# Attention score pipeline: the hand-over of the two-bank PSUM score buffers s1 and s2 between TensorE, VectorE and ScalarE, with the semaphore counts that depend on it

A Trainium2 kernel in raw Bass, reviewed for correctness before it was run.

## The reference

~~~python
import numpy as np
import jax
import jax.numpy as jnp
def _softmax(x, axis=-1):
    return jax.nn.softmax(x, axis=axis)
def _gelu(x):
    return jax.nn.gelu(x, approximate=True)
def _silu(x):
    return jax.nn.silu(x)
def _sigmoid(x):
    return jax.nn.sigmoid(x)
def _layernorm(x, axis=-1, eps=1e-05):
    m = jnp.mean(x, axis=axis, keepdims=True)
    v = jnp.var(x, axis=axis, keepdims=True)
    return (x - m) / jnp.sqrt(v + eps)
def _scatter_add(tgt, idx, src, axis=0):
    return tgt.at[idx].add(src)
def _segment_sum(src, seg, n):
    return jax.ops.segment_sum(src, seg, n)
kernel_name = 'mk_seq_preln_d1_jaxref_r8_44b17c'
def setup_inputs(seed: int=0):
    np.random.seed(seed)
    _w = jnp.asarray
    def _L0_attn_setup():
        import jax, jax.numpy as jnp
        import numpy as np
        B, S, D, H = (2, 256, 128, 16)
        HD = D // H
        key = jax.random.key(seed)
        ks = jax.random.split(key, 5)
        scale = 1.0 / np.sqrt(D)
        x = jax.random.normal(ks[0], (B, S, D), dtype=jnp.float32)
        W_Q = jax.random.uniform(ks[1], (D, D), jnp.float32, -scale, scale)
        W_K = jax.random.uniform(ks[2], (D, D), jnp.float32, -scale, scale)
        W_V = jax.random.uniform(ks[3], (D, D), jnp.float32, -scale, scale)
        W_O = jax.random.uniform(ks[4], (D, D), jnp.float32, -scale, scale)
        return {'x': x, 'W_Q': W_Q, 'W_K': W_K, 'W_V': W_V, 'W_O': W_O}
    _L0_attn_in = _L0_attn_setup()
    def _L0_ffn_setup():
        import jax, jax.numpy as jnp
        import numpy as np
        E = 8
        K = 2
        key = jax.random.key(seed)
        ks = jax.random.split(key, 6)
        B, S, D, F = (4, 256, 128, 512)
        s_d = 1.0 / np.sqrt(D).astype(np.float32)
        s_f = 1.0 / np.sqrt(F).astype(np.float32)
        return {'x': jax.random.normal(ks[0], (B, S, D), jnp.float32), 'ln_w': jnp.ones((D,), jnp.float32), 'Wg': jax.random.normal(ks[1], (D, E), jnp.float32) * s_d, 'bg': jnp.zeros((E,), jnp.float32), 'W1a': jax.random.normal(ks[2], (E, D, F), jnp.float32) * s_d, 'b1a': jnp.zeros((E, F), jnp.float32), 'W1b': jax.random.normal(ks[3], (E, D, F), jnp.float32) * s_d, 'b1b': jnp.zeros((E, F), jnp.float32), 'W2': jax.random.normal(ks[4], (E, F, D), jnp.float32) * s_f, 'b2': jnp.zeros((E, D), jnp.float32)}
    _L0_ffn_in = _L0_ffn_setup()
    _d = {'L0_attn_x': _L0_attn_in['x'], 'L0_attn_W_Q': _L0_attn_in['W_Q'], 'L0_attn_W_K': _L0_attn_in['W_K'], 'L0_attn_W_V': _L0_attn_in['W_V'], 'L0_attn_W_O': _L0_attn_in['W_O'], 'L0_ffn_ln_w': _L0_ffn_in['ln_w'], 'L0_ffn_Wg': _L0_ffn_in['Wg'], 'L0_ffn_bg': _L0_ffn_in['bg'], 'L0_ffn_W1a': _L0_ffn_in['W1a'], 'L0_ffn_b1a': _L0_ffn_in['b1a'], 'L0_ffn_W1b': _L0_ffn_in['W1b'], 'L0_ffn_b1b': _L0_ffn_in['b1b'], 'L0_ffn_W2': _L0_ffn_in['W2'], 'L0_ffn_b2': _L0_ffn_in['b2']}
    _x0 = _d['L0_attn_x']
    _d['L0_attn_x'] = jax.random.normal(jax.random.fold_in(jax.random.key(seed), 1), (32, 256, 128), dtype=_x0.dtype)
    del _x0
    return _d
def reference(L0_attn_x, L0_attn_W_Q, L0_attn_W_K, L0_attn_W_V, L0_attn_W_O, L0_ffn_ln_w, L0_ffn_Wg, L0_ffn_bg, L0_ffn_W1a, L0_ffn_b1a, L0_ffn_W1b, L0_ffn_b1b, L0_ffn_W2, L0_ffn_b2):
    def _L0_attn_ref(x, W_Q, W_K, W_V, W_O):
        import jax, jax.numpy as jnp
        import numpy as np
        B, S, D, H = (2, 256, 128, 16)
        HD = D // H
        b, s, d = x.shape
        Q = (x @ W_Q.T).reshape(b, s, H, HD).transpose(0, 2, 1, 3)
        K = (x @ W_K.T).reshape(b, s, H, HD).transpose(0, 2, 1, 3)
        V = (x @ W_V.T).reshape(b, s, H, HD).transpose(0, 2, 1, 3)
        attn = jnp.einsum('bhqd,bhkd->bhqk', Q, K) / jnp.sqrt(jnp.float32(HD))
        slopes = 1.0 / (2.0 ** 8) ** ((jnp.arange(H, dtype=jnp.float32) + 1) / H)
        pos = jnp.arange(s)
        rel = jnp.minimum(pos[None, :] - pos[:, None], 0).astype(jnp.float32)
        bias = slopes[:, None, None] * rel[None, :, :]
        causal = pos[None, :] <= pos[:, None]
        attn = jnp.where(causal[None, None], attn + bias[None], -jnp.inf)
        attn = jax.nn.softmax(attn, axis=-1)
        out = jnp.einsum('bhqk,bhkd->bhqd', attn, V)
        out = out.transpose(0, 2, 1, 3).reshape(b, s, d)
        return out @ W_O.T
    def _L0_ffn_ref(x, ln_w, Wg, bg, W1a, b1a, W1b, b1b, W2, b2):
        import jax, jax.numpy as jnp
        import numpy as np
        E = 8
        K = 2
        B, S, D = x.shape
        eps = jnp.finfo(x.dtype).eps
        xn = x * jax.lax.rsqrt(jnp.mean(x * x, axis=-1, keepdims=True) + eps) * ln_w
        logits = xn @ Wg + bg
        vals, idx = jax.lax.top_k(logits, K)
        topk_w = jax.nn.softmax(vals, axis=-1)
        we = jnp.sum(jax.nn.one_hot(idx, E, dtype=x.dtype) * topk_w[..., None], axis=-2)
        T = B * S
        xf = xn.reshape(T, D)
        wef = we.reshape(T, E).T
        def step(acc, params):
            W1a_e, b1a_e, W1b_e, b1b_e, W2_e, b2_e, w_e = params
            a = xf @ W1a_e + b1a_e
            b = xf @ W1b_e + b1b_e
            y = jax.nn.silu(a) * b @ W2_e + b2_e
            return (acc + w_e[:, None] * y, None)
        out0 = jnp.zeros_like(xf)
        out, _ = jax.lax.scan(step, out0, (W1a, b1a, W1b, b1b, W2, b2, wef))
        return out.reshape(B, S, D)
    x = L0_attn_x
    x = x + _L0_attn_ref(_layernorm(x, axis=-1), L0_attn_W_Q, L0_attn_W_K, L0_attn_W_V, L0_attn_W_O)
    x = x + _L0_ffn_ref(_layernorm(x, axis=-1), L0_ffn_ln_w, L0_ffn_Wg, L0_ffn_bg, L0_ffn_W1a, L0_ffn_b1a, L0_ffn_W1b, L0_ffn_b1b, L0_ffn_W2, L0_ffn_b2)
    return x
_drawn_inputs = setup_inputs
def setup_inputs(seed=0):
    import zlib
    import numpy as np
    out = dict(_drawn_inputs(seed))
    spreads = {'L0_ffn_ln_w': (1.0, 0.2),
     'L0_ffn_bg': (0.0, 0.1),
     'L0_ffn_b1a': (0.0, 0.1),
     'L0_ffn_b1b': (0.0, 0.1),
     'L0_ffn_b2': (0.0, 0.1)}
    factors = {}
    for name, (base, spread) in spreads.items():
        noise = np.random.default_rng([zlib.crc32(name.encode()), seed]).standard_normal(out[name].shape)
        drawn = base * np.exp(spread * noise) if base else spread * noise
        out[name] = jnp.asarray(drawn.astype(out[name].dtype))
    for name, factor in factors.items():
        out[name] = (out[name] * factor).astype(out[name].dtype)
    return out
~~~

## The kernel before

This version passed the check below.

Parts that the change does not touch are left out, as marked.

~~~python
import concourse.bass as bass
from concourse import mybir
from contextlib import ExitStack
def build_program(nc, x_in, wq_in, wk_in, wv_in, wo_in, const_f32, const_bf16, ln_w_in, wg_in, bg_in, w1a_in, b1_in,
                  w1b_in, w2_in, b2_in, route_f32, route_bf16, empty_in, result_rows_in, out):
    fp32 = mybir.dt.float32
    fp32r = mybir.dt.float32r
    bf16 = mybir.dt.bfloat16
    i32, u32 = mybir.dt.int32, mybir.dt.uint32
    ALU = mybir.AluOpType
    ACT = mybir.ActivationFunctionType
    AX = mybir.AxisListType
    P = 128
    NB, S, D = x_in.shape
    H, HD = 16, 8
    NT = S // P
    NC, NG = 4, 4
    TILES = NB * NT
    EPS = 1e-5
    RMS_EPS = 2.0 ** -23
    E, _, F = w1a_in.shape
    FC = F // P
    CHUNK = 4 * P
    SLOT_TILES = 2 * TILES * P // CHUNK + E - 1
    REGION = TILES * P // CHUNK + 1
    EMPTY_TILES = SLOT_TILES - 2 * TILES * P // CHUNK
    RT = 2 * NT
    QT = 4
    END_LINKS = 17
    QUADS = TILES // QT
    ROW = D + 4
    QK_SCALE = float(HD) ** -0.5
    ctx = ExitStack()
    with ctx:
        def sb(name, shape, dt):
            return ctx.enter_context(nc.sbuf_tensor(name, shape, dt))
        def sem(name):
            return ctx.enter_context(nc.semaphore(name))
# ... lines 39 to 43 left out
        xs_dram = nc.dram_tensor("expert_inputs", [(E * REGION + EMPTY_TILES) * CHUNK, ROW], fp32, kind="Internal").ap()
        ys_dram = nc.dram_tensor("expert_outputs", [2 * TILES * P + (EMPTY_TILES + E) * CHUNK, D], fp32, kind="Internal").ap()
# ... lines 46 to 64 left out
        with ExitStack() as part_a:
            def sba(name, shape, dt):
                return part_a.enter_context(nc.sbuf_tensor(name, shape, dt))
# ... lines 68 to 89 left out
            va = sba("va", [P, 2, NT, H, 32], fp32)
            negmax = sba("negmax", [P, NT, 2, NG], fp32)
            parts = sba("parts", [P, NT, 2, NG, 2], fp32r)
            maxT = sba("maxT", [8, 2, 2 * S], fp32r)
            pk0 = sba("pk0", [P, 2, NG, S], fp32)
            pk1 = sba("pk1", [P, 2, 2, NG, P], fp32)
            oT = sba("oT", [P, 2, NC, S], fp32)
            rden = sba("rden", [P, NT, H], fp32)
# ... lines 98 to 152 left out
            s1 = part_a.enter_context(nc.psum_tensor("s1", [P, 2, 512], fp32))
            s2 = part_a.enter_context(nc.psum_tensor("s2", [P, 2, 512], fp32))
            X = [part_a.enter_context(nc.psum_tensor(f"x{i}", [P, 512], fp32)) for i in range(4)]
# ... lines 156 to 177 left out
            split_done = sem("split_done")
            s1_ps = sem("s1_ps")
            max_ready = sem("max_ready")
            maxT_ps = sem("maxT_ps")
            max_hi = sem("max_hi")
            maxT_ready = sem("maxT_ready")
            max_placed = [sem(f"max_placed{p}") for p in range(2)]
            s2_ps = sem("s2_ps")
            exp_ready = sem("exp_ready")
            pv_ps = sem("pv_ps")
            oT_ready = sem("oT_ready")
# ... lines 189 to 195 left out
            FIRST, LAST = -2, NB + 4
            STEADY = 6
            HALVES = 2 * NB
            def schedule(eng, iteration):
# ... lines 200 to 204 left out
                with eng.Fori(STEADY, NB - 4, 2) as i:
                    for h in range(2):
                        iteration(i, h, even=True)
                    for h in range(2):
                        iteration(i + 1, h, even=False)
# ... lines 210 to 213 left out
            def cap(value, limit):
                return min(value, limit) if isinstance(value, int) else value
            def as_rows(buffer):
                return buffer[:, 0:RT * 2 * ROW].rearrange("p (t a r) -> p t a r", t=RT, a=2)
            last_rows = (as_rows(pk0[:, :, :, :].rearrange("p c g s -> p (c g s)")),
                         as_rows(pk1[:, :, :, :, :].rearrange("p a c g s -> p (a c g s)")))
            def rows_and_slots(i):
                if isinstance(i, int) and i >= NB:
# ... lines 222 to 231 left out
            def _(sp):
# ... lines 233 to 249 left out
                load_x(2, NB - 2, rest_loaded)
                for ab, src in enumerate((w1a_in, w1b_in)):
                    sp.dma_start(w1[:, :, ab, :], src.rearrange("e p f -> p e f")).then_inc(experts_loaded, 16)
                sp.dma_start(b1[:, :, :], b1_in).then_inc(experts_loaded, 16)
                sp.dma_start(xs_dram[E * REGION * CHUNK:, :], empty_in[E * CHUNK:, :]).then_inc(empty_filled, 16)
                def iteration(i, h, even):
                    n, p = i + h, 1 - h
                    if within(n):
                        g = 2 * i + 1 + h
                        buf = (0 if even else 1) if h == 0 else (1 if even else 0)
                        sp.wait_ge(qm_ready, g + 1)
                        sp.wait_ge(maxT_ready, g + 1)
                        for head in range(NG):
                            row = 32 * head + 28
                            sp.dma_start(qm[buf][row:row + 2, 2 * p:2 * p + 2, head, :].bitcast(fp32),
                                         maxT[2 * head:2 * head + 2, p, :].rearrange("a (c s) -> a c s", c=2).bitcast(fp32)
                                         ).then_inc(max_placed[p], 16)
                schedule(sp, iteration)
                sp.wait_ge(routed, 1)
                tails = nc.values_load_multi_w_load_instructions(tail_row[0:1, :], [sp.engine], min_val=0,
                                                                 max_val=E * REGION * CHUNK - CHUNK)[1]
                for e in range(E):
                    sp.dma_start(xs_dram[bass.ds(tails[e], CHUNK), :], empty_in[e * CHUNK:(e + 1) * CHUNK, :]).then_inc(tails_filled, 16)
            @block.gpsimd
            def _(pool):
                def zero(buf):
                    return nc.gpsimd.memset(buf.bitcast(fp32), 0.0)
                def inverse_deviation(n):
                    pool.wait_ge(stats_ready, n + 1)
                    pool.sem_inc(turn_p, 1)
                    nc.gpsimd.tensor_scalar(var_eps[:, :], mean_var[:, :, 1], 1.0, EPS, ALU.mult,
                                            ALU.add).then_inc(var_ready, 1)
                    pool.wait_ge(var_ready, n + 1)
                    nc.gpsimd.tensor_tensor(rstd[:, :], var_eps[:, :], minus_half.to_broadcast([P, NT]),
                                            ALU.pow).then_inc(rstd_ready, 1)
                def masked_queries(i, h, even):
                    g = 2 * i + 2 + h
                    buf = 1 if even else 0
                    pool.wait_ge(stack_q, g + 1)
                    wait(pool, s2_ps, 3 * (g - 3))
                    pool.wait_ge(rstd_ready, cap(i + 3, NB))
                    if picks_at(i, even):
                        if h == 0:
                            pool.wait_ge(scale_ready, i - 2)
                            wait(pool, scattered, 64 * (i - 4))
                    if sends_at(i, even) and h == 1:
                        pool.wait_ge(scattered, 64 * (i - 4))
                    pool.sem_inc(turn_p, 1)
                    for head in range(NG):
                        last = nc.gpsimd.tensor_scalar(qm[buf][32 * head:32 * head + 32, 2 * h:2 * h + 2, head, :],
                                                       qs[32 * head:32 * head + 32, 2 * h:2 * h + 2, :].bitcast(fp32), 1.0,
                                                       0.0, ALU.mult, ALU.add)
                    last.then_inc(qm_ready, 1)
                def scale_group(i):
                    links = [0]
                    def link(instruction):
                        links[0] += 1
                        instruction.then_inc(dev_chain, 2)
                        pool.wait_ge(dev_chain, 6 * (i - 4) + 2 * links[0])
                    tt = nc.gpsimd.tensor_tensor
                    half = minus_half.to_broadcast([P, RT])
                    pool.wait_ge(mv_saved, i - 2)
                    wait(pool, xf_ready, i - 4)
                    pool.sem_inc(turn_p, 1)
                    link(nc.gpsimd.tensor_scalar(dev[0][:, :], var_now[:, :], 1.0, EPS, ALU.mult, ALU.add))
                    link(tt(dev[1][:, :], dev[0][:, :], half, ALU.pow))
                    link(tt(dev[2][:, :], dev[1][:, :], dev[1][:, :], ALU.mult))
                    link(tt(dev[3][:, :], dev[2][:, :], var_now[:, :], ALU.mult))
                    pool.sem_inc(turn_p, 1)
                    link(nc.gpsimd.tensor_scalar(dev[4][:, :], dev[3][:, :], 1.0, RMS_EPS, ALU.mult, ALU.add))
                    link(tt(dev[5][:, :], dev[4][:, :], half, ALU.pow))
                    assert links[0] == 6
                    tt(scale[:, :], dev[1][:, :], dev[5][:, :], ALU.mult).then_inc(scale_ready, 2)
                def send_rows(i, h):
                    rows, slots = rows_and_slots(i)
                    pool.wait_ge(slots_ready, i - 3)
                    pool.sem_inc(turn_p, 1)
                    for t in range(2 * h, 2 * h + 2):
                        for choice in range(2):
# ... lines 329 to 331 left out
                def iteration(i, h, even):
                    if within(i + 1):
                        masked_queries(i, h, even)
                    wait(pool, qm_ready, cap(2 * i + 3 + h, HALVES))
                    if h == 1 and (not isinstance(i, int) or i + 3 < NB):
                        inverse_deviation(i + 3)
# ... lines 338 to 350 left out
                zero(qm[1][:, :, :, :])
                pool.wait_ge(w_loaded, 96)
                inverse_deviation(0)
                nc.gpsimd.memset(va[:, :, :, :, :].rearrange("p a t h e -> p (a t h e)"), 0.0).then_inc(zeroed, 1)
                pool.wait_ge(zeroed, 1)
                nc.gpsimd.memset(va[:, :, :, :, HD:HD + 1], 1.0).then_inc(zeroed, 1)
                schedule(pool, iteration)
            @block.scalar
            def _(act):
                def iteration(i, h, even):
                    par = 0 if even else 1
                    n_p, p_p, g_p = pair_of(i, h)
                    n_m, g_m = i + h, 2 * i + 1 + h
                    if within(n_m):
                        act.wait_ge(maxT_ps, g_m + 1)
                        wait(act, max_placed[1 - h], 64 * n_m)
                        nc.scalar.copy(maxT[:, 1 - h, :], X[2][0:8, :]).then_inc(maxT_ready, 1)
                    if within(n_p):
                        act.wait_ge(proj_k, g_p + 1)
                        wait(act, stack_k, g_p)
                        nc.scalar.copy(hi[:, 0, :, :].rearrange("p c s -> p (c s)"), X[1][:, :]).then_inc(hi_k, 1)
                    n_v, g_v = i - 1 + h, 2 * i - 1 + h
                    if within(n_v):
                        act.wait_ge(pv_ps, 2 * g_v + 2)
                        wait(act, oq_ps, 2 * (i - 2 + h))
                        nc.scalar.copy(oT[:, par if h else 1 - par, 2 * (1 - h):2 * (1 - h) + 2, :].rearrange("p c s -> p (c s)"),
                                       X[0][:, :]).then_inc(oT_ready, 1)
                    g = 2 * i + h
                    if within(i):
                        act.wait_ge(s2_ps, 3 * g + 1)
                        wait(act, pv_ps, 2 * g - 2)
                        nc.scalar.activation(pk1[:, h, :, :, :].rearrange("p c g q -> p c (g q)"), s2[:, :, :],
                                             ACT.Exp).then_inc(exp_ready, 1)
                    if h == 0 and within(i - 2):
                        act.wait_ge(onT_ps, i - 1)
                        nc.scalar.copy(onT[:, :], X[3][:, 0:S]).then_inc(onT_ready, 1)
                    if h == 1 and within(i + 1):
                        act.wait_ge(v_ps, i + 2)
                        nc.scalar.copy(va[:, 1 - par, :, :, 0:HD],
                                       X[3][:, S:2 * S].rearrange("p (t h d) -> p t h d", t=NT, h=H)).then_inc(v_ready, 1)
                    if within(n_p):
                        act.wait_ge(proj_q, g_p + 1)
                        wait(act, stack_q, g_p)
                        nc.scalar.copy(hi[:, 1, :, :].rearrange("p c s -> p (c s)"), X[2][:, :]).then_inc(hi_q, 1)
                    for u in (1, 2):
                        if within(i):
                            act.wait_ge(s2_ps, 3 * g + u + 1)
                            wait(act, pv_ps, 2 * g - 2 + u)
                            nc.scalar.activation(pk0[:, u - 1, :, :].rearrange("p (b h) q -> p b (h q)", b=2), s2[:, :, :],
                                                 ACT.Exp).then_inc(exp_ready, 1)
                    if h == 0 and within(i + 2):
                        act.wait_ge(xnT_ps, i + 3)
                        wait(act, v_ps, i + 1)
                        nc.scalar.copy(xnT[:, par, :], X[3][:, 0:S]).then_inc(xnT_ready, 1)
                    if h == 1 and picks_at(i, even):
                        act.wait_ge(xfT_ps, i - 2)
                        nc.scalar.copy(xfT[:, :], X[3][:, :]).then_inc(xfT_ready, 2)
                schedule(act, iteration)
            @block.vector
            def _(dve):
                tt, ts_, stt = nc.vector.tensor_tensor, nc.vector.tensor_scalar, nc.vector.scalar_tensor_tensor
                reduce = nc.vector.tensor_reduce
                def layer_stats(n):
                    for t in range(NT):
                        nc.vector.bn_stats(stats[:, t, :], xs[:, NT * n + t, :]).then_inc(bn, 1)
                    dve.wait_ge(bn, 2 * n + 2)
                    dve.sem_inc(turn_a, 1)
                    for t in range(NT):
                        last = nc.vector.bn_aggr(mean_var[:, t, :], stats[:, t, :])
                    last.then_inc(stats_ready, 1)
                def normalise(n):
                    dve.wait_ge(rstd_ready, n + 1)
                    wait(dve, xnT_ps, n)
                    for t in range(NT):
                        last = ts_(xn[:, t, :], xs[:, NT * n + t, :], mean_var[:, t, 0:1], rstd[:, t:t + 1], ALU.subtract,
                                   ALU.mult)
                    last.then_inc(xn_ready, 1)
                def stack(q, buf, par, p, g):
                    dve.wait_ge(hi_q if q else hi_k, g + 1)
                    if q:
                        wait(dve, s1_ps, 3 * (g - 1))
                        wait(dve, qm_ready, g - 1)
                    else:
                        wait(dve, s2_ps, 3 * (g - 3))
                    dst = qs[:, 2 * p:2 * p + 2, :] if q else ks[:, par, 2 * p:2 * p + 2, :]
                    stt(dst, hi[:, q, :, :].bitcast(fp32), lo_rows_q if q else lo_rows_k,
                        X[1 + q][:, :].rearrange("p (c s) -> p c s", c=2), ALU.mult, ALU.add).then_inc(stack_q if q else stack_k, 1)
                def masked_keys(par, p, g):
                    dve.wait_ge(stack_k, g + 1)
                    wait(dve, s1_ps, 3 * (g - 1))
                    for head in range(NG):
                        last = nc.vector.tensor_copy(km[32 * head:32 * head + 32, 2 * p:2 * p + 2, head, :],
                                                     ks[32 * head:32 * head + 32, par, 2 * p:2 * p + 2, :])
                    last.then_inc(km_ready, 1)
                def maxima(g, u):
                    dve.wait_ge(s1_ps, 3 * g + u + 1)
                    if u == 0:
                        wait(dve, split_done, g)
                        src = s1[:, :, :].rearrange("p b (g k) -> p (b g) k", k=P)
                        dst = negmax[:, 0, :, :].rearrange("p c g -> p (c g)")
                    else:
                        src = s1[:, :, :].rearrange("p b (g k) -> p (b g) k", k=S)
                        dst = negmax[:, 1, u - 1, :]
                    reduce(dst, src, AX.X, ALU.max, negate=True).then_inc(max_ready, 1)
                def split_maxima(g):
                    dve.wait_ge(max_ready, 3 * g + 3)
                    wait(dve, maxT_ps, g)
                    nc.vector.tensor_copy(parts[:, :, :, :, 0], negmax[:, :, :, :]).then_inc(max_hi, 1)
                    dve.wait_ge(max_hi, g + 1)
                    tt(parts[:, :, :, :, 1], negmax[:, :, :, :], parts[:, :, :, :, 0].bitcast(fp32),
                       ALU.subtract).then_inc(split_done, 1)
                def weighted_values(i, t):
                    dve.wait_ge(oq_ps, 2 * i - 1 + t)
                    wait(dve, onT_ps, i - 1)
                    o = X[1][:, :].rearrange("p (h e) -> p h e", h=H)
                    nc.vector.reciprocal(rden[:, t, :], o[:, :, HD]).then_inc(rden_ready, 1)
                    dve.wait_ge(rden_ready, 2 * i - 1 + t)
                    tt(on[:, t, :, :], o[:, :, 0:HD], rden[:, t, :].unsqueeze(2).to_broadcast([P, H, HD]),
                       ALU.mult).then_inc(on_ready, 1)
                def add_attention(i):
                    dve.wait_ge(y_ps, i - 1)
                    xt = xs[:, bass.ds(NT * (i - 2), NT), :]
                    tt(xt, X[3][:, S:2 * S].rearrange("p (t d) -> p t d", t=NT), xt, ALU.add).then_inc(x1_ready, 1)
                    dve.wait_ge(x1_ready, i - 1)
                    dve.sem_inc(turn_a, 1)
                    for t in range(NT):
                        nc.vector.bn_stats(stats1[:, t, :], xs[:, bass.ds(NT * (i - 2) + t, 1), :]
                                           .rearrange("p a d -> p (a d)")).then_inc(bn1, 1)
                    dve.wait_ge(bn1, 2 * (i - 1))
                    wait(dve, mv_saved, i - 2)
                    dve.sem_inc(turn_a, 1)
                    for t in range(NT):
                        last = nc.vector.bn_aggr(mv1[:, t, :], stats1[:, t, :])
                    last.then_inc(mv1_ready, 1)
                def save_statistics(i, even):
                    dve.wait_ge(mv1_ready, i - 1)
                    nc.vector.tensor_copy(mv_all[:, bass.ds(NT * (i - 2), NT), :], mv1[:, :, :])
                    if even:
                        wait(dve, scale_ready, i - 2)
                    start = 0 if even else NT
                    nc.vector.tensor_copy(var_now[:, start:start + NT], mv1[:, :, 1]).then_inc(mv_saved, 1)
                def scaled_rows(i):
# ... lines 493 to 505 left out
                def pick_expert(choice, group2):
# ... lines 507 to 514 left out
                    if choice == 0:
# ... lines 516 to 518 left out
                        dve.wait_ge(lg_taken, group2 + 2)
                    lg = rest if choice else logits
                    link(reduce(first[:, choice, :], lg[:, :, :], AX.X, ALU.max))
                    nc.vector.tensor_copy(best[:, choice, bass.ds(2 * group2, RT)], first[:, choice, :])
                    link(tt(marks[:, :, :], lg[:, :, :], over_e(first[:, choice, :]), ALU.is_equal))
                    link(tt(marks[:, :, :], marks[:, :, :], pref, ALU.mult))
                    link(reduce(foremost[:, choice, :], marks[:, :, :], AX.X, ALU.max))
                    link(tt(top[:, choice, :, :], pref, over_e(foremost[:, choice, :]), ALU.is_equal))
                    if choice == 0:
                        link(stt(rest[:, :, :], top[:, 0, :, :], -3e38, lg[:, :, :], ALU.mult, ALU.add))
                    else:
                        link(tt(chosen[:, :, :], top[:, 0, :, :], top[:, 1, :, :], ALU.add))
                        dve.sem_inc(chosen_ready, 2)
                    assert links[0] == 6 * choice + 6
                def places_of_rows(i):
# ... lines 534 to 544 left out
                    link(tt(places[:, :, :, :], top[:, :, :, :], place[:, :, :].unsqueeze(1).to_broadcast([P, 2, RT, E]), ALU.mult))
                    link(reduce(slot[:, :, :], places[:, :, :, :], AX.X, ALU.add))
                    link(nc.vector.tensor_copy(rows_and_slots(i)[1][:, :, :], slot[:, :, :]))
                    assert links[0] == 5
# ... lines 549 to 558 left out
                def iteration(i, h, even):
                    par = 0 if even else 1
                    n_p, p_p, g_p = pair_of(i, h)
                    par_p = 1 - par if h == 0 else par
                    g = 2 * i + 2 + h
                    if isinstance(i, int) and i == -1 and h == 1:
# ... lines 565 to 612 left out
                n_ = SLOT_TILES + 3
                numbers = slot_numbers.unsqueeze(2).to_broadcast([1, n_, E])
                link(tt(past[:, :, :], numbers, ends[0:1, 3, :].unsqueeze(1).to_broadcast([1, n_, E]), ALU.is_ge))
                link(nc.vector.tensor_reduce(expert_f[:, :], past[:, :, 0:E - 1], AX.X, ALU.add))
                link(nc.vector.tensor_copy(expert[:, :], expert_f[:, :]))
                link(tt(skips[:, :, :], past[:, :, :], skip[0:1, :].unsqueeze(1).to_broadcast([1, n_, E]), ALU.mult))
                link(nc.vector.tensor_reduce(tile_f[:, 0, :], skips[:, :, :], AX.X, ALU.add))
                link(tt(tile_f[:, 1, :], tile_f[:, 0, :], slot_numbers, ALU.add))
                link(nc.vector.tensor_copy(slot_tile[:, :], tile_f[:, 1, :]))
                nc.vector.tensor_copy(tail_row[:, :], next_rows[0:1, :]).then_inc(routed, 1)
                assert links[0] == END_LINKS
            @block.tensor
            def _(pe):
                pe.wait_ge(w_loaded, 96)
                pe.wait_ge(wq_scaled, 1)
                pe.wait_ge(wb_scaled, 1)
                def project(q, par, p):
                    w, const = ((wk, const_k), (wq, const_q))[q]
                    for c in range(2):
                        ch = 2 * p + c
                        dst = X[1 + q][:, c * S:(c + 1) * S]
                        nc.tensor.matmul(dst, const[:, ch, :], pos_rows, start=True, stop=False)
                        last = nc.tensor.matmul(dst, w[:, ch, :], xnT[:, par, :], start=False, stop=True)
                    last.then_inc(proj_q if q else proj_k, 1)
                def scores_for_max(g, p, u):
                    if u == 0:
                        pe.wait_ge(km_ready, g + 1)
                        pe.wait_ge(stack_q, g + 1)
                    wait(pe, max_ready, 3 * g + u)
                    for b in range(2):
                        if u == 0:
                            c = 2 * p + b
                            nc.tensor.matmul(s1[:, b, :], qs[:, c, 0:P], km[:, c, :, 0:P], start=True, stop=False)
                            last = nc.tensor.matmul(s1[:, b, :], ident_bf, causal, start=False, stop=True)
                        else:
                            c = 2 * p + u - 1
                            nc.tensor.matmul(s1[:, b, :], qs[:, c, P:S], km[:, c, 2 * b:2 * b + 2, :], start=True, stop=False)
                            diag = s1[:, b, :].rearrange("p (g k) -> p g k", g=2)[:, :, P:S]
                            last = nc.tensor.matmul(diag, ident_bf, causal[:, 0:2 * P], start=False, stop=True)
                    last.then_inc(s1_ps, 1)
                def scores_for_exp(i, g, p, par, u):
                    if u == 0:
                        pe.wait_ge(max_placed[p], 64 * (i + 1))
                    wait(pe, exp_ready, 3 * g + u)
                    for b in range(2):
                        if u == 0:
                            c = 2 * p + b
                            nc.tensor.matmul(s2[:, b, :], ks[:, par, c, P:S], qm[par][:, c, :, P:S], start=True, stop=False)
                            last = nc.tensor.matmul(s2[:, b, :], ident_bf, causalT, start=False, stop=True)
                        else:
                            c = 2 * p + u - 1
                            nc.tensor.matmul(s2[:, b, :], ks[:, par, c, 0:P], qm[par][:, c, 2 * b:2 * b + 2, :],
                                             start=True, stop=False)
                            diag = s2[:, b, :].rearrange("p (g q) -> p g q", g=2)[:, :, 0:P]
                            last = nc.tensor.matmul(diag, ident_bf, causalT[:, 0:2 * P], start=False, stop=True)
                    last.then_inc(s2_ps, 1)
                def weigh_values(g, p, par, c):
                    pe.wait_ge(exp_ready, 3 * g + 2 + c)
                    if c == 0:
                        wait(pe, oT_ready, g)
                    first_head = NG * (2 * p + c)
                    for head in range(NG):
                        nc.tensor.matmul(X[0][32 * head:32 * head + 32, c * S:(c + 1) * S], va[:, par, 0, first_head + head, :],
                                         pk0[:, c, head, :], start=True, stop=False)
                    for head in range(NG):
                        last = nc.tensor.matmul(X[0][32 * head:32 * head + 32, c * S + P:(c + 1) * S],
                                                va[:, par, 1, first_head + head, :], pk1[:, p, c, head, :], start=False, stop=True)
                    last.then_inc(pv_ps, 1)
                def transpose_rows(i):
                    pe.wait_ge(xf_ready, i - 2)
                    for t in range(RT):
                        last = nc.tensor.transpose(X[3][:, t * P:(t + 1) * P], rows_and_slots(i)[0][:, t, 0, 0:D], ident)
                    last.then_inc(xfT_ps, 2)
                def router(i):
                    pe.wait_ge(xfT_ready, i - 2)
                    for t in range(RT):
                        last = nc.tensor.matmul(X[3][:, t * E:(t + 1) * E], xfT[:, t * P:(t + 1) * P], wg[:, :],
                                                start=True, stop=True)
                    last.then_inc(lg_done, 2)
                def count_rows(i):
                    pe.wait_ge(chosen_ready, i - 3)
                    for t in range(RT + 1):
                        for earlier in range(t):
                            last = nc.tensor.matmul(X[3][:, t * E:(t + 1) * E], ones, chosen[:, earlier, :],
                                                    start=earlier == 0, stop=t == RT and earlier == RT - 1)
                        if t < RT:
                            last = nc.tensor.matmul(X[3][:, t * E:(t + 1) * E], before, chosen[:, t, :], start=t == 0, stop=True)
                    last.then_inc(place_ps, 2)
                def iteration(i, h, even):
                    par = 0 if even else 1
                    n_p, p_p, g_p = pair_of(i, h)
                    par_p = 1 - par if h == 0 else par
                    g_e, g_m = 2 * i + h, 2 * i + 2 + h
                    if within(i - 1 + h):
                        weigh_values(g_e - 1, 1 - h, par if h else 1 - par, 1)
                    if within(i + 1):
                        scores_for_max(g_m, h, 0)
# ... lines 710 to 732 left out
                    if h == 1 and within(i + 1):
                        pe.wait_ge(xnT_ready, cap(i + 3, NB))
                        wait(pe, x1_ready, i - 1)
                        for t in range(NT):
                            last = nc.tensor.matmul(X[3][:, S + t * D:S + (t + 1) * D], xnT[:, 1 - par, t * P:(t + 1) * P], wv[:, :],
                                                    start=True, stop=True)
                        last.then_inc(v_ps, 1)
                    if within(i + 1):
# ... lines 741 to 750 left out
                    if h == 0 and within(i - 2):
                        pe.wait_ge(onT_ready, i - 1)
                        for t in range(NT):
                            last = nc.tensor.matmul(X[3][:, S + t * D:S + (t + 1) * D], onT[:, t * P:(t + 1) * P], wo[:, :],
                                                    start=True, stop=True)
                        last.then_inc(y_ps, 1)
                    if h == 1 and picks_at(i, even):
# ... lines 758 to 785 left out
        with ExitStack() as part_b:
            def sbb(name, shape, dt):
                return part_b.enter_context(nc.sbuf_tensor(name, shape, dt))
            def psb(name, shape, dt=fp32):
                return part_b.enter_context(nc.psum_tensor(name, shape, dt))
# ... lines 791 to 831 left out
            def experts(eng, first, n):
                return nc.values_load_multi_w_load_instructions(expert[0:1, bass.ds(first + 1, n)], [eng.engine],
                                                                min_val=0, max_val=E - 1)[1]
            def slot_schedule(eng, iteration, load=True):
                def step(j):
                    e = experts(eng, max(j - 1, -1), 3) if load else None
                    if load and j < 0:
                        e = (None,) + e
# ... lines 840 to 842 left out
                with eng.Fori(1, SLOT_TILES // 2, 1) as k:
                    e = experts(eng, 2 * k - 1, 4) if load else (0,) * 4
                    for s in range(2):
                        iteration(k, s, e[s:s + 3], nxt=True, mid=True, last=True)
                for j in range(SLOT_TILES - 1, SLOT_TILES + 1):
                    step(j)
# ... lines 849 to 889 left out
            @block_b.gpsimd
            def _(pool):
                def iteration(k, s, e, nxt, mid, last):
                    if last:
                        pool.wait_ge(y_ready, 2 * k + s)
                        pool.sem_inc(turn, 1)
                        for t in range(4):
                            nc.gpsimd.indirect_dma_start(
                                ys_dram, bass.IndirectOffsetOnAxis(result_now[:, 1 - s, t:t + 1], 0),
                                ys[:, 1 - s, t, :], None).then_inc(y_scattered[1 - s], 16)
                slot_schedule(pool, iteration, load=False)
            @block_b.scalar
            def _(act):
                act.wait_ge(exp_wanted, 1)
                nc.scalar.activation(t64[1][:, :], t64[0][:, :], ACT.Exp).then_inc(exp_done, 1)
                act.wait_ge(routed, 1)
                act.wait_ge(experts_loaded, 48)
                def iteration(k, s, e, nxt, mid, last):
                    j = 2 * k + s
# ... lines 909 to 914 left out
                    if mid:
                        act.wait_ge(bias_ready, j + 1)
                    for c in range(FC):
                        if mid:
                            act.wait_ge(ab_done, 8 * j + 2 * c + 1)
                            nc.scalar.activation(sa[:, c % 2, :], ab_ps[c % 2][0][:, :], ACT.Silu,
                                                 bias=bias_now[:, s, c:c + 1]).then_inc(silu_ready, 1)
                        if nxt and c == 0:
                            act.wait_ge(xgT_ps, j + 2)
                            wait(act, ab_done, 8 * j)
                            nc.scalar.copy(xhl[:, 1 - s, 0, :], xt_ps[:, :]).then_inc(xhi_ready, 1)
                        if nxt and mid and c == 1:
                            weights()
                slot_schedule(act, iteration)
                with act.Fori(0, QUADS // 4, 1) as k:
                    for m in range(4):
                        act.wait_ge(y_loaded[m], 32 * (k + 1))
                        for t in range(QT):
                            last = nc.scalar.activation(yg[:, m, 1, t, :], yg[:, m, 1, t, :], ACT.Identity, bias=0.0,
# ... lines 934 to 936 left out
            def _(dve):
# ... lines 938 to 950 left out
                def iteration(k, s, e, nxt, mid, last):
# ... lines 952 to 960 left out
                    if last:
                        dve.wait_ge(next_taken, j)
                        wait(dve, y_scattered[o], 64 * (k if s else k - 1))
                        nc.vector.tensor_copy(result_now[:, o, :], result_next[:, o, :]).then_inc(next_moved, 1)
                    if nxt:
# ... lines 966 to 1042 left out
def layout_constants():
# ... lines 1044 to 1046 left out
    P, S, NC, NG, H, E, TILES = 128, 256, 4, 4, 16, 8, 64
# ... lines 1048 to 1073 left out
    b16 = np.concatenate([np.eye(P), np.tile(causal, (1, 4)), np.tile(causal.T, (1, 4)), pos,
                          const_q.reshape(P, -1), const_k.reshape(P, -1)], 1).astype(bf16)
    route = np.concatenate([np.tile(E - np.arange(E), (P, 1)), np.tile(17 * 512 * np.arange(E), (P, 1)),
                            np.tile(np.arange(2 * TILES // 4 + E + 2) - 1.0, (P, 1))],
# ... lines 1078 to 1090 left out
def kernel(L0_attn_x, L0_attn_W_Q, L0_attn_W_K, L0_attn_W_V, L0_attn_W_O, L0_ffn_ln_w, L0_ffn_Wg, L0_ffn_bg, L0_ffn_W1a,
# ... lines 1092 to 1096 left out
    E, F, D = L0_ffn_W2.shape
# ... lines 1098 to 1104 left out
    for n, a in enumerate(ins):
        a = np.ascontiguousarray(a)
        arrays[f"in_{n}_dram"] = a
        args.append(nc.dram_tensor(f"in_{n}_dram", a.shape, mybir.dt.from_np(a.dtype), kind="ExternalInput").ap())
    args.append(nc.dram_tensor("out_0_dram", L0_attn_x.shape, mybir.dt.float32, kind="ExternalOutput").ap())
# ... lines 1110 to 1113 left out
~~~

## The change

The attention part produces scores in two PSUM tensors of two banks each, `s1` for the row maxima and `s2` for the exponentials. The change hands over one bank at a time: TensorE signals after each bank, VectorE reduces or ScalarE exponentiates that bank alone, and TensorE refills it as soon as its own reader is done. The four semaphores `s1_ps`, `s2_ps`, `max_ready` and `exp_ready` therefore count six units per group instead of three, and every wait on them is rescaled. The aim is to let matmuls in one bank overlap with reads of the other.

~~~diff
--- before.py
+++ after.py
@@ -285,9 +285,9 @@
                 def masked_queries(i, h, even):
                     g = 2 * i + 2 + h
                     buf = 1 if even else 0
                     pool.wait_ge(stack_q, g + 1)
-                    wait(pool, s2_ps, 3 * (g - 3))
+                    wait(pool, s2_ps, 6 * (g - 3))
                     pool.wait_ge(rstd_ready, cap(i + 3, NB))
                     if picks_at(i, even):
                         if h == 0:
                             pool.wait_ge(scale_ready, i - 2)
@@ -376,12 +376,13 @@
                         nc.scalar.copy(oT[:, par if h else 1 - par, 2 * (1 - h):2 * (1 - h) + 2, :].rearrange("p c s -> p (c s)"),
                                        X[0][:, :]).then_inc(oT_ready, 1)
                     g = 2 * i + h
                     if within(i):
-                        act.wait_ge(s2_ps, 3 * g + 1)
                         wait(act, pv_ps, 2 * g - 2)
-                        nc.scalar.activation(pk1[:, h, :, :, :].rearrange("p c g q -> p c (g q)"), s2[:, :, :],
-                                             ACT.Exp).then_inc(exp_ready, 1)
+                        for b in range(2):
+                            act.wait_ge(s2_ps, 6 * g + b + 1)
+                            nc.scalar.activation(pk1[:, h, b, :, :].rearrange("p g q -> p (g q)"), s2[:, b, :],
+                                                 ACT.Exp).then_inc(exp_ready, 1)
                     if h == 0 and within(i - 2):
                         act.wait_ge(onT_ps, i - 1)
                         nc.scalar.copy(onT[:, :], X[3][:, 0:S]).then_inc(onT_ready, 1)
                     if h == 1 and within(i + 1):
@@ -393,12 +394,13 @@
                         wait(act, stack_q, g_p)
                         nc.scalar.copy(hi[:, 1, :, :].rearrange("p c s -> p (c s)"), X[2][:, :]).then_inc(hi_q, 1)
                     for u in (1, 2):
                         if within(i):
-                            act.wait_ge(s2_ps, 3 * g + u + 1)
                             wait(act, pv_ps, 2 * g - 2 + u)
-                            nc.scalar.activation(pk0[:, u - 1, :, :].rearrange("p (b h) q -> p b (h q)", b=2), s2[:, :, :],
-                                                 ACT.Exp).then_inc(exp_ready, 1)
+                            for b in range(2):
+                                act.wait_ge(s2_ps, 6 * g + 2 * u + b + 1)
+                                nc.scalar.activation(pk0[:, u - 1, 2 * b:2 * b + 2, :].rearrange("p h q -> p (h q)"),
+                                                     s2[:, b, :], ACT.Exp).then_inc(exp_ready, 1)
                     if h == 0 and within(i + 2):
                         act.wait_ge(xnT_ps, i + 3)
                         wait(act, v_ps, i + 1)
                         nc.scalar.copy(xnT[:, par, :], X[3][:, 0:S]).then_inc(xnT_ready, 1)
@@ -427,34 +429,36 @@
                     last.then_inc(xn_ready, 1)
                 def stack(q, buf, par, p, g):
                     dve.wait_ge(hi_q if q else hi_k, g + 1)
                     if q:
-                        wait(dve, s1_ps, 3 * (g - 1))
+                        wait(dve, s1_ps, 6 * (g - 1))
                         wait(dve, qm_ready, g - 1)
                     else:
-                        wait(dve, s2_ps, 3 * (g - 3))
+                        wait(dve, s2_ps, 6 * (g - 3))
                     dst = qs[:, 2 * p:2 * p + 2, :] if q else ks[:, par, 2 * p:2 * p + 2, :]
                     stt(dst, hi[:, q, :, :].bitcast(fp32), lo_rows_q if q else lo_rows_k,
                         X[1 + q][:, :].rearrange("p (c s) -> p c s", c=2), ALU.mult, ALU.add).then_inc(stack_q if q else stack_k, 1)
                 def masked_keys(par, p, g):
                     dve.wait_ge(stack_k, g + 1)
-                    wait(dve, s1_ps, 3 * (g - 1))
+                    wait(dve, s1_ps, 6 * (g - 1))
                     for head in range(NG):
                         last = nc.vector.tensor_copy(km[32 * head:32 * head + 32, 2 * p:2 * p + 2, head, :],
                                                      ks[32 * head:32 * head + 32, par, 2 * p:2 * p + 2, :])
                     last.then_inc(km_ready, 1)
                 def maxima(g, u):
-                    dve.wait_ge(s1_ps, 3 * g + u + 1)
                     if u == 0:
                         wait(dve, split_done, g)
-                        src = s1[:, :, :].rearrange("p b (g k) -> p (b g) k", k=P)
-                        dst = negmax[:, 0, :, :].rearrange("p c g -> p (c g)")
-                    else:
-                        src = s1[:, :, :].rearrange("p b (g k) -> p (b g) k", k=S)
-                        dst = negmax[:, 1, u - 1, :]
-                    reduce(dst, src, AX.X, ALU.max, negate=True).then_inc(max_ready, 1)
+                    for b in range(2):
+                        dve.wait_ge(s1_ps, 6 * g + 2 * u + b + 1)
+                        if u == 0:
+                            src = s1[:, b, :].rearrange("p (g k) -> p g k", k=P)
+                            dst = negmax[:, 0, b, :]
+                        else:
+                            src = s1[:, b, :].rearrange("p (g k) -> p g k", k=S)
+                            dst = negmax[:, 1, u - 1, 2 * b:2 * b + 2]
+                        reduce(dst, src, AX.X, ALU.max, negate=True).then_inc(max_ready, 1)
                 def split_maxima(g):
-                    dve.wait_ge(max_ready, 3 * g + 3)
+                    dve.wait_ge(max_ready, 6 * g + 6)
                     wait(dve, maxT_ps, g)
                     nc.vector.tensor_copy(parts[:, :, :, :, 0], negmax[:, :, :, :]).then_inc(max_hi, 1)
                     dve.wait_ge(max_hi, g + 1)
                     tt(parts[:, :, :, :, 1], negmax[:, :, :, :], parts[:, :, :, :, 0].bitcast(fp32),
@@ -637,10 +641,10 @@
                 def scores_for_max(g, p, u):
                     if u == 0:
                         pe.wait_ge(km_ready, g + 1)
                         pe.wait_ge(stack_q, g + 1)
-                    wait(pe, max_ready, 3 * g + u)
                     for b in range(2):
+                        wait(pe, max_ready, 6 * g + 2 * u + b - 1)
                         if u == 0:
                             c = 2 * p + b
                             nc.tensor.matmul(s1[:, b, :], qs[:, c, 0:P], km[:, c, :, 0:P], start=True, stop=False)
                             last = nc.tensor.matmul(s1[:, b, :], ident_bf, causal, start=False, stop=True)
@@ -648,14 +652,14 @@
                             c = 2 * p + u - 1
                             nc.tensor.matmul(s1[:, b, :], qs[:, c, P:S], km[:, c, 2 * b:2 * b + 2, :], start=True, stop=False)
                             diag = s1[:, b, :].rearrange("p (g k) -> p g k", g=2)[:, :, P:S]
                             last = nc.tensor.matmul(diag, ident_bf, causal[:, 0:2 * P], start=False, stop=True)
-                    last.then_inc(s1_ps, 1)
+                        last.then_inc(s1_ps, 1)
                 def scores_for_exp(i, g, p, par, u):
                     if u == 0:
                         pe.wait_ge(max_placed[p], 64 * (i + 1))
-                    wait(pe, exp_ready, 3 * g + u)
                     for b in range(2):
+                        wait(pe, exp_ready, 6 * g + 2 * u + b - 1)
                         if u == 0:
                             c = 2 * p + b
                             nc.tensor.matmul(s2[:, b, :], ks[:, par, c, P:S], qm[par][:, c, :, P:S], start=True, stop=False)
                             last = nc.tensor.matmul(s2[:, b, :], ident_bf, causalT, start=False, stop=True)
@@ -664,11 +668,11 @@
                             nc.tensor.matmul(s2[:, b, :], ks[:, par, c, 0:P], qm[par][:, c, 2 * b:2 * b + 2, :],
                                              start=True, stop=False)
                             diag = s2[:, b, :].rearrange("p (g q) -> p g q", g=2)[:, :, 0:P]
                             last = nc.tensor.matmul(diag, ident_bf, causalT[:, 0:2 * P], start=False, stop=True)
-                    last.then_inc(s2_ps, 1)
+                        last.then_inc(s2_ps, 1)
                 def weigh_values(g, p, par, c):
-                    pe.wait_ge(exp_ready, 3 * g + 2 + c)
+                    pe.wait_ge(exp_ready, 2 * (3 * g + 2 + c))
                     if c == 0:
                         wait(pe, oT_ready, g)
                     first_head = NG * (2 * p + c)
                     for head in range(NG):
~~~

## The check

The check is the build for the chip, then a run in the instruction-level simulator with its race detector on. The run must end, and the outputs must be finite and agree with the reference within bounds. The ways it can end:

A. it passes
B. a data race: two accesses to the same memory (SBUF, PSUM or DRAM) that nothing orders, a PSUM bank conflict among them
C. a semaphore race: a wait that different increments can meet, or an increment or clear that is not ordered with a wait and can change what the wait sees
D. deadlock or hang: instructions wait on each other for ever, whether the build finds the cycle, the simulator stops, or the run times out
E. NaN or inf turns up in an output or on the way
F. wrong values: finite, but they differ from the reference by more than the check allows
G. a read of memory that was never written or still holds another tile's data, or an access out of bounds
H. the build refuses the kernel: no space, an operand or instruction that the hardware rules do not allow, or a check of the builder such as low-precision accumulation
I. the chip stops the program with an error

## The review, before the run

Number the units k = 6g + 2u + b. Both producer loops and both consumer loops visit (g, u, b) in that order, so unit k brings its semaphore to k + 1.

**Refill of s1 (least trusted).** TensorE now runs `wait(pe, max_ready, 6 * g + 2 * u + b - 1)` inside the `b` loop. The previous user of bank b is unit k-2, whose reduce brings `max_ready` to k-1, which is exactly the value awaited. At g=1, u=0, b=0 the wait is 5, reached by unit 4 = (0,2,0), the last user of bank 0. At b=1 it is 6, reached by unit 5. At g=0 the values are -1 and 0. The helper already received such values (`2 * g - 2`, `3 * g + u` at zero).

**Refill of s2.** `wait(pe, exp_ready, 6 * g + 2 * u + b - 1)` has the same arithmetic against the ScalarE exponentials.

**Bank conflicts.** `s1` and `s2` are `[P, 2, 512]` fp32, so each b is one 2 KiB bank. With four `X` tensors of one bank each, the eight banks are used exactly. TensorE may write bank 1-b while the reader holds bank b. The PSUM page of the Trainium skill makes only the same bank and quadrant a collision.

**Consumers.** `dve.wait_ge(s1_ps, 6 * g + 2 * u + b + 1)` and the ScalarE waits `6 * g + b + 1` and `6 * g + 2 * u + b + 1` are k + 1. `last.then_inc(...)` moved inside the `b` loop, after the causal-mask matmul that closes that bank, so no half-accumulated bank is read.

**Lost implied ordering.** The b=1 wait is 6g+2u, the old 3g+u scaled, so after each call TensorE knows as much as before. Only the b=0 matmuls start earlier. They read `qs`, `km`, `ks` and `qm`, which `km_ready`, `stack_q` and `max_placed` cover, and write only bank 0.

**Rescaled waits.**
- `masked_queries` and the key side of `stack` use `6 * (g - 3)`: groups through g-4 are finished, the previous users of that `qm` or `ks` half.
- The query side of `stack` and `masked_keys` use `6 * (g - 1)`: groups through g-2.
- `split_maxima` waits for 6g+6, all six reduces.
- `weigh_values` waits for `2 * (3 * g + 2 + c)`: 6g+4 covers `pk1` and `pk0[:, 0]`, and 6g+6 covers `pk0[:, 1]`.

**Buffers written by the split readers.**
- `negmax` is still guarded by `wait(dve, split_done, g)`.
- `pk1` is guarded by `pv_ps` at 2g-2, the end of group g-2. `pk0[:, u - 1]` is guarded by 2g-2+u, the read in group g-1.
- These waits moved ahead of the score waits, but both still precede the same instruction.

**Shapes.**
- For u=0, `s1[:, b, :]` as [P,4,128] reduces to `negmax[:, 0, b, :]`, [P,4].
- For u>0, [P,2,256] reduces to `negmax[:, 1, u - 1, 2 * b:2 * b + 2]`.
- `pk1[:, h, b]` and `pk0[:, u - 1, 2 * b:2 * b + 2, :]` both flatten to 512. Head order matches the matmul slice `2 * b:2 * b + 2`.
- All entries formerly written are still written, with the same numerics.

**Semaphore races.** Each of the four semaphores has a single incrementing engine, in order. Two increments can now be pending where previously there was one, but `pv_ps` already worked that way with waits on intermediate values. The largest count is 6 × 64 = 384, below the 2048 of `max_placed`.

**Deadlock.** Every new wait is equal to or weaker than the old one at the same point in its engine's order, and each has its producer earlier in the same dependency chain. No cycle is added.

**Build.** No new instruction kind appears. The loop body has more distinct register expressions such as 12i + constant, so register pressure is a small risk. The other residue is an omitted line that waits on one of the four semaphores with the old factor. Every visible use is converted.

Chances: A 90%, B 3%, C 1%, D 2%, E 0.5%, F 1.5%, G 0.5%, H 1%, I 0.5%.

Forecast: A

## The result

The version passed the check.

## Which parts matter

Each of these was run through the same check:

- the change without its part at lines 380 to 400 (from `act.wait_ge(s2_ps, 3 * g + 1)`) of the kernel before: failed with a data race ("PsumBankConflict: PSUM bank conflict (core 0): Activation READ(s2) and the earlier PE WRITE(s2) both use PSUM bank 3, partitions 0-31, and nothing orders them: the earlier instruction is PE instruction #74 and engine Activation is only synchronized with PE instructions through #72. Two engines may not access one 2048-byte PSUM bank within the same 32-partition quadrant at the same time, reads included and whether or not their bytes overlap (here partitions 0-127 on PE and 0-127 on Activation): the bank is one single-ported RAM per partition and the hardw")
- the change without its part at lines 431 to 440 (from `wait(dve, s1_ps, 3 * (g - 1))`) of the kernel before: passed the check
- the change without its part at lines 446 to 456 (from `dve.wait_ge(s1_ps, 3 * g + u + 1)`) of the kernel before: failed with a data race ("PsumBankConflict: PSUM bank conflict (core 0): DVE READ(s1) and the earlier PE WRITE(s1) both use PSUM bank 1, partitions 0-31, and nothing orders them: the earlier instruction is PE instruction #14 and engine DVE is only synchronized with PE instructions through #12. Two engines may not access one 2048-byte PSUM bank within the same 32-partition quadrant at the same time, reads included and whether or not their bytes overlap (here partitions 0-127 on PE and 0-127 on DVE): the bank is one single-ported RAM per partition and the hardware does not arbitrat")

## Why

Number the hand-overs k = 6g + 2u + b. TensorE, VectorE and ScalarE all visit (g, u, b) in that order, so finishing unit k brings its semaphore to k + 1.

**Reader against writer.** `last.then_inc(s1_ps, 1)` and `last.then_inc(s2_ps, 1)` now sit inside the `b` loop, after the causal-mask matmul of that bank. The readers wait for exactly that count: `dve.wait_ge(s1_ps, 6 * g + 2 * u + b + 1)` and, on ScalarE, `6 * g + b + 1` and `6 * g + 2 * u + b + 1`. Each reads one bank, `s1[:, b, :]` or `s2[:, b, :]`.

Two runs show that this part is needed. With the old VectorE lines 446 to 456, or the old ScalarE lines from 380, the check reports a PSUM bank conflict. At g = 0, u = 0 the old wait asks for 1, which the new TensorE code gives after bank 0 alone, while the old read covers both banks.

The messages fit: PSUM bank 1 for `s1`, bank 3 for `s2`. In each, the reader is synchronized two PE instructions short of the conflicting write, and two matmuls is what one bank takes.

**Writer against the earlier reader.** `wait(pe, max_ready, 6 * g + 2 * u + b - 1)` and its twin on `exp_ready` ask for k - 1, which unit k - 2, the last user of the same bank, supplies. For g = 1, u = 0 the values are 5 and 6, supplied by units 4 and 5. A constant one lower would let TensorE overwrite a bank not yet read. That slip was not run.

Meanwhile TensorE may fill the other bank. The Trainium skill's page "PSUM — Partial Sum Buffer" measures accesses to different banks as clean.

**Consumers of the results.** `weigh_values` waits for `2 * (3 * g + 2 + c)`. That is 6g + 4 for c = 0, which covers all of `pk1` for the group and both halves of `pk0[:, 0]`; 6g + 6 adds `pk0[:, 1]`. `split_maxima` waits for `6 * g + 6`, all six reduces. An unscaled count would no longer ask for all of these results; neither was run alone, so whether other ordering would cover them is not known.

**Reuse guards on VectorE.** With lines 431 to 440 left at the old factor, the check still passes. At g = 2, for example, `masked_keys` then waits for `s1_ps` at 3 where the scaled wait asks for 6. So on the checked run other ordering covers these reuses.

A likely cover is the ScalarE order. The parity line `par_p = 1 - par if h == 0 else par` suggests that `pair_of` gives g_p = 2i + 3 + h.
- Before it increments `hi_k` for that group, ScalarE has passed its `s2_ps` waits through group 2i + h - 1 = g_p - 4. That is what `6 * (g - 3)` asks for.
- It has also copied `maxT` for group 2i + 1 + h = g_p - 2. That is what `6 * (g - 1)` asks for, if the matmul behind `maxT_ps` follows the maxima.

VectorE waits for `hi_k` or `hi_q` in `stack`, and `masked_keys` follows `stack_k`. Since `pair_of` and the VectorE loop body are left out above, this is an inference.

**Not settled.** The TensorE part, the `masked_queries` wait and the `weigh_values` wait were not run separately. No run shows whether the overlap saves time.

## On a chip

The pass does not show that the finer hand-over is faster on a chip: each read that was split in two adds one instruction, and the Trainium skill's page "Advanced Engine Details and Errata" says ScalarE and VectorE expose their memory latency between instructions. The PSUM page says the chip neither arbitrates nor stalls when two engines access one bank and quadrant at once, but ends with an error status and mostly wrong data for colliding reads, so safety there rests on the semaphore order the simulator checked; no chip run is shown.

## The review in hindsight

The review forecast A and was right. The deciding step was numbering the units k = 6g + 2u + b and reducing both directions to one rule: the reader needs k + 1, and the refill needs the count left by unit k - 2, that is k - 1. It worked this out at g = 1, where "the wait is 5, reached by unit 4", so the group boundary was tested as well.

The two failing runs fit its reader rule: with the readers left unconverted, the second bank was the one exposed. Its note that the b = 1 wait equals the old wait scaled was also useful, because it limits TensorE's earlier start to the bank 0 matmuls.

One point it left unexamined is which rescaled waits carry the order. It listed the query and key sides of `stack` and `masked_keys` with their meanings, and those meanings are correct. It then named an unconverted wait in an omitted line as a remaining risk, beside register pressure. The run with lines 431 to 440 unscaled passes, so a missed conversion of that kind need not fail the check. Comparing these waits with ScalarE's order before `hi_k` might have suggested this. The forecast does not depend on it.

## What to carry to other kernels

When a hand-over is split from a whole buffer to single PSUM banks, number the hand-overs in one sequence. Check that each reader waits for k + 1 and that each refill waits for the last reader of the same bank. Convert producer and readers together: a reader left on the old count and the old extent read a bank with nothing ordering it after that bank's write, in both runs that tried it. A pass with a rescaled wait left at its old, weaker value shows at most that something else ordered the accesses on that run, so find that ordering before removing or trusting the wait.
